# A change to a kernel

A Trainium2 kernel in Tile for eight cores. Each change is traced through the code before it is run; then its result is given, and at the end why.

## The inputs

From the reference program:

~~~python
kernel_name = 'mk_conv_preact_d2_conv_nchw512_8159a9'
_drawn_inputs = setup_float32
def setup_float32(seed: int = 0):
    np.random.seed(seed)
    _w = jnp.asarray
    def _rec_inputs():
        import jax
        import jax.numpy as jnp
        _gk = jax.random.key(0)
        x = -0.0005207 + 1.001 * jax.random.normal(jax.random.fold_in(_gk, 1), (1, 512, 64, 64), jnp.float32)
        return x
    x = _rec_inputs()
    def _L0_conv_setup():
        import jax, jax.numpy as jnp
        import numpy as np
        HEADS = 8
        def _conv1x1(x, w, gain):
            return jnp.einsum('bcxy,oc->boxy', x, w * gain)
        key = jax.random.key(0)
        ks = jax.random.split(key, 5)
        B, C, H, W = (1, 512, 64, 64)
        dim_inner = 512
        fmap = jax.random.normal(ks[0], (B, C, H, W), jnp.float32)
        wq = jax.random.normal(ks[1], (dim_inner, C), jnp.float32)
        wk = jax.random.normal(ks[2], (dim_inner, C), jnp.float32)
        wv = jax.random.normal(ks[3], (dim_inner, C), jnp.float32)
        wo = jax.random.normal(ks[4], (C, dim_inner), jnp.float32)
        return {'fmap': fmap, 'wq': wq, 'wk': wk, 'wv': wv, 'wo': wo}
    _L0_conv_all = _L0_conv_setup()
    _L0_conv_in = {k: v for k, v in _L0_conv_all.items() if k in ('wq', 'wk', 'wv', 'wo', )}
    del _L0_conv_all
    def _L1_conv_setup():
        import jax, jax.numpy as jnp
        import numpy as np
        SCOPE = 63
        IN_CHANNELS = 512
        DAMP = 0.12
        STD = 8.0
        def _mexican_hat(scope, damping, std):
            x = jnp.arange(scope, dtype=jnp.float32) - (scope - 1) / 2.0
            norm = damping * (2.0 / (jnp.sqrt(3.0 * std) * np.pi ** 0.25))
            k = norm * (1.0 - (x / std) ** 2) * jnp.exp(-x ** 2 / (2.0 * std ** 2))
            return k[None, None, :]
        def _pad_roll(k, in_channels, scope):
            pad_left = (in_channels - scope) // 2
            pad_right = in_channels - scope - pad_left
            padded = jnp.concatenate([jnp.zeros((pad_left,), k.dtype), k, jnp.zeros((pad_right,), k.dtype)])
            return jnp.roll(padded, in_channels // 2 + 1)
        key = jax.random.key(0)
        activations = jax.random.normal(key, (32, IN_CHANNELS, 56, 56), dtype=jnp.float32)
        inhibition_filter = _mexican_hat(SCOPE, DAMP, STD)
        return {'activations': activations, 'inhibition_filter': inhibition_filter}
    _L1_conv_all = _L1_conv_setup()
    _L1_conv_in = {k: v for k, v in _L1_conv_all.items() if k in ('inhibition_filter', )}
    del _L1_conv_all
    return {
        "x": x,
        "L0_conv_wq": _L0_conv_in["wq"],
        "L0_conv_wk": _L0_conv_in["wk"],
        "L0_conv_wv": _L0_conv_in["wv"],
        "L0_conv_wo": _L0_conv_in["wo"],
        "L1_conv_inhibition_filter": _L1_conv_in["inhibition_filter"],
    }
def setup_float32(seed=0):
    import zlib
    import numpy as np
    out = dict(_drawn_inputs(seed))
    spreads = {}
    factors = {}
    for name, (base, spread) in spreads.items():
        noise = np.random.default_rng([zlib.crc32(name.encode()), seed]).standard_normal(out[name].shape)
        drawn = base * np.exp(spread * noise) if base else spread * noise
        out[name] = jnp.asarray(drawn.astype(out[name].dtype))
    for name, factor in factors.items():
        out[name] = (out[name] * factor).astype(out[name].dtype)
    return out
def setup_inputs():
    return {k: jnp.asarray(v).astype(jnp.bfloat16) for k, v in setup_float32(0).items()}
~~~

## The kernel

This version passes the check below. Lines that stand in the diff are not repeated here, as marked.

~~~python
import numpy as np
import ml_dtypes
from concourse import mybir, bass
from concourse.kernels.custom_comms.operand import get_peer_info
from concourse.libnrt import ArmIdentity
BF = mybir.dt.bfloat16
F32 = mybir.dt.float32
ALL = [list(range(8))]
AF = mybir.ActivationFunctionType
ALU = mybir.AluOpType
AX = mybir.AxisListType
ET = mybir.EngineType
GAIN = 1.0 / float(np.sqrt(512.0))
EPS = 1e-5
NT = 8
SAFE = 200.0
CORE = ("core_a", "core_b", "hbm")
def input_shard_spec():
    return {
        "L0_conv_wq": (CORE, None),
        "L0_conv_wk": (CORE, None),
        "L0_conv_wv": (CORE, None),
    }
_PA = {}
def _logical_to_pa(l):
    if not _PA:
        for k in range(128):
            a = ArmIdentity(k, n=128)
            _PA[a.logical] = a.pa
    return _PA[l]
def _consts():
    p = np.arange(128)
    g1 = (p[:, None] // 32 == np.arange(4)[None, :]) / 32.0
    k8 = np.zeros((128, 4, 2))
    for g in range(32):
# ... lines 36 to 42 stand in the diff
    for t in range(8):
        sel8[t, t, :] = 1.0
    c = np.concatenate([g1, k8.reshape(128, 8), q32, gm2, sel2, sel8.reshape(128, 1024)], axis=1)
    return c.astype(np.float32)
def kernel(tc, ins, outs):
    nc = tc.nc
    x = ins["x"].rearrange("b c h w -> (b c) (h w)")
    of = outs[0].rearrange("b c h w -> (b c) (h w)")
    wq, wk, wv, wo = (ins["L0_conv_" + n] for n in ("wq", "wk", "wv", "wo"))
    filt = ins["L1_conv_inhibition_filter"]
    consts = nc.inline_tensor(_consts(), name="constf")
    ident_d = nc.inline_tensor(np.eye(128).astype(ml_dtypes.bfloat16), name="constb")
    with (
        tc.sbuf_pool(name="sb", bufs=1) as sb,
        tc.sbuf_pool(name="pp", bufs=24) as pp,
        tc.sbuf_pool(name="wk", bufs=2) as wkp,
        tc.tile_pool(name="dr", bufs=1, space=bass.MemoryType.DRAM) as dr,
        tc.psum_pool(name="ps", bufs=2) as ps_s,
        tc.psum_pool(name="pa", bufs=1) as ps_a,
        tc.psum_pool(name="pm", bufs=2) as ps_m,
    ):
        ct = sb.tile([128, 1300], F32, name="ct")
        G1, K8, Q32 = ct[:, 0:4], ct[0:32, 4:12], ct[0:32, 12:140]
        GM2, SEL2 = ct[:, 140:148], ct[0:8, 148:276]
        sel8 = ct[0:8, 276:1300].rearrange("r (t i) -> r t i", t=8)
        ident = sb.tile([128, 128], BF, name="ident")
        wqk_sb = sb.tile([128, 512], BF, name="wqk_sb")
        wv_sb = sb.tile([64, 512], BF, name="wv_sb")
        wo_sb = sb.tile([128, 4, 512], BF, name="wo_sb")
        woT = sb.tile([64, 8, 512], BF, name="woT")
        xs = sb.tile([128, 2048], BF, name="xs")
        xbig = sb.tile([128, NT * 2048], BF, name="xbig")
        xt = [xbig[:, t * 2048:(t + 1) * 2048].rearrange("p (k f) -> p k f", k=4) for t in range(NT)]
        big = [xbig[:, m * 4096:(m + 1) * 4096].rearrange("p (r f) -> p r f", r=8) for m in range(4)]
# ... lines 77 to 84 stand in the diff
        um = sb.tile([128, 256], mybir.dt.uint8, name="um")
        zero = sb.tile([128, 256], BF, name="zero")
        oh8 = sb.tile([64, 8, 8], F32, name="oh8")
        mx = sb.tile([128, NT, 8], F32, name="mx")
        flag = sb.tile([1, 1], mybir.dt.int32, name="flag")
        Vr = sb.tile([128, 32, 64], BF, name="Vr")
        AAr = sb.tile([8, 2, 2, 128], F32, name="AAr")
        kT = [sb.tile([128, 2, 128], BF, name=f"kT{t}") for t in range(NT)]
        Vp = [sb.tile([128, 4, 65], BF, name=f"Vp{t}") for t in range(NT)]
# ... lines 94 to 100 stand in the diff
        Tt = sb.tile([128, 384], BF, name="Tt")
        scr = dr.tile([128, 512], BF, name="scr")
        gst = sb.tile([32, 2], F32, name="gst")
# ... lines 104 to 150 stand in the diff
                    nc.tensor.transpose(pw[:, k, :], wqk_sb[:, k * 128:(k + 1) * 128], ident[:])
                for k in range(4):
# ... lines 153 to 158 stand in the diff
                    nc.vector.bn_stats(st1[:, i, :], xs[:, i * 512:(i + 1) * 512])
                nc.vector.bn_aggr(mv1[:], st1[:])
                nc.vector.scalar_tensor_tensor(mv1[:, 1:2], mv1[:, 0:1], mv1[:, 0:1], mv1[:, 1:2], ALU.mult, ALU.add)
                pg = ps_m.tile([128, 512], F32, name="pg", tag="misc")
                nc.tensor.matmul(pg[0:4, 0:2], G1, mv1[:], start=True, stop=True)
# ... lines 164 to 215 stand in the diff
                        nc.gpsimd.tensor_tensor(box["ks"][:], kT[t][:], kT[t][:], ALU.mult)
                    def v_mm():
                        box["v"] = ps_m.tile([128, 512], F32, name="pvv", tag="misc")
                        v = box["v"]
                        for jb in range(4):
                            for k in range(4):
                                nc.tensor.matmul(v[:, jb * 64:(jb + 1) * 64], xt[t][:, k, jb * 128:(jb + 1) * 128],
                                                 wS[:, k, 128:192], start=(jb == 0 and k == 0), stop=(k == 3),
                                                 skip_group_check=True)
                    def aa_mm():
                        v = box["v"]
                        for jb in range(4):
                            nc.tensor.matmul(v[:, 256 + jb:257 + jb], box["qs"][:, jb * 128:(jb + 1) * 128],
                                             ones2[0:64, 0:1], start=False, stop=True, skip_group_check=True)
                        for g in range(2):
                            nc.tensor.matmul(v[:, 260 + 2 * g:262 + 2 * g], box["ks"][:, g, :], ones2[:],
                                             start=False, stop=True, skip_group_check=True)
                        w = wkp.tile([128, 4], F32, name="wj")
                        nc.scalar.activation(w[:], v[:, 256:260], AF.Exp, scale=-0.125)
                        nc.vector.tensor_tensor(Vp[t][:, :, 0:64], v[:, 0:256].rearrange("p (j d) -> p j d", d=64),
                                                w[:].unsqueeze(2).broadcast_to([128, 4, 64]), ALU.mult)
                        nc.vector.tensor_copy(Vp[t][:, :, 64], w[:])
                        nc.vector.tensor_copy(mx[:, t, :], v[:, 256:264])
                    return [(1050, qk_mm), (600, v_mm), (150, aa_mm)]
                P = {}
                acc = {}
                def QK(b, t, g):
                    s = ps_s.tile([128, 2, 512], F32, name="S", tag="S")
                    for h in range(2):
                        r = slice(64 * h, 64 * h + 64)
                        nc.tensor.matmul(s[:, h, :], kT[t][r, g, :], qT[b][r, :], start=True, stop=True)
                    pt = pp.tile([128, 2, 512], BF, name="P", tag="P")
                    nc.scalar.activation(pt[:], s[:], AF.Exp, scale=0.25)
                    P[(b, t, g)] = pt
                def AV(b, t, g):
                    if b not in acc:
                        acc[b] = [ps_a.tile([128, 512], F32, name=f"acc{h}", tag=f"acc{h}") for h in range(2)]
                    pt = P.pop((b, t, g))
                    first = (t == 0 and g == 0)
                    last = (t == NT - 1 and g == 1)
                    for e in range(2):
                        jb = 2 * g + e
                        for i in range(4):
                            for h in range(2):
                                r = slice(64 * h, 64 * h + 64)
                                nc.tensor.matmul(acc[b][h][:, i * 65:(i + 1) * 65], pt[r, e, i * 128:(i + 1) * 128],
                                                 Vp[t][r, jb, :], start=(first and e == 0 and i == 0),
                                                 stop=(last and e == 1), skip_group_check=True)
                def finish(b):
# ... lines 265 to 272 stand in the diff
                    nc.vector.tensor_tensor(on[:], so[:, :, 0:64], rc[:].unsqueeze(2).broadcast_to([128, 4, 64]), ALU.mult)
                    if b < 3:
                        nc.vector.copy_predicated(on[:].rearrange("p i d -> p (i d)"), um[:], zero[:])
                    def tr():
                        p = ps_m.tile([64, 512], BF, name="ptr", tag="misc")
                        for i in range(4):
                            nc.tensor.transpose(p[:, i * 128:(i + 1) * 128], on[:, i, :], ident[:])
                        nc.vector.scalar_tensor_tensor(oT[b][:], p[:], bv[:], slowT[:, b * 512:(b + 1) * 512],
                                                       ALU.subtract, ALU.add)
                        cc.remote_dma_broadcast_einops(rx[b][:], oT[b][:], remote_sem=s_a2a[b],
                                                       rearrange="R d (S u) -> S d R u")
                        cc.wait_inc(s_a2a[b], 16, acquire=[rx[b][:]])
                    return tr
                def proj(b):
                    p = ps_m.tile([128, 4, 64], F32, name="py", tag="misc")
                    for m in range(4):
                        for h in range(8):
# ... lines 290 to 298 stand in the diff
                        for h in range(8):
                            nc.tensor.transpose(p[:, h, :], wo_sb[:, m, h * 64:(h + 1) * 64], ident[:])
                        nc.vector.tensor_copy(woT[:, :, m * 128:(m + 1) * 128], p[:])
                    return (600, f, None)
                def range_flag():
                    mr = wkp.tile([128, 1], BF, name="mr")
                    nc.vector.tensor_reduce(mr[:], mx[:].rearrange("p t c -> p (t c)"), AX.X, ALU.max)
                    p = ps_m.tile([128, 512], F32, name="pfl", tag="misc")
                    nc.tensor.matmul(p[0:1, 0:128], mr[:], ident[:], start=True, stop=True)
                    m1 = wkp.tile([1, 1], F32, name="m1")
                    nc.vector.tensor_reduce(m1[:], p[0:1, 0:128], AX.X, ALU.max)
                    nc.vector.tensor_scalar(flag[:], m1[:], SAFE, None, ALU.is_le)
                def true_max_path():
                    safe = nc.values_load(flag[0:1, 0:1], engines=[ET.PE, ET.Activation, ET.DVE], min_val=0, max_val=1)
                    with tc.If(safe == 0):
                        paa = ps_m.tile([8, 512], F32, name="paa", tag="misc")
                        for t in range(NT):
                            sq = wkp.tile([64, 512], F32, name="sqf")
                            nc.vector.tensor_tensor(sq[:], qT[t][0:64, :], qT[t][0:64, :], ALU.mult)
                            nc.tensor.matmul(paa[:], oh8[:, t, :], sq[:], start=(t == 0), stop=(t == NT - 1))
                        nc.vector.tensor_scalar(AAr[:].rearrange("r g e j -> r (g e j)"), paa[:], -0.5, None, ALU.mult)
                        for t in range(NT):
                            v = ps_m.tile([128, 4, 64], F32, name="pvs", tag="misc")
                            for jb in range(4):
                                for k in range(4):
                                    nc.tensor.matmul(v[:, jb, :], xt[t][:, k, jb * 128:(jb + 1) * 128],
                                                     wS[:, k, 128:192], start=(jb == 0 and k == 0), stop=(k == 3),
                                                     skip_group_check=True)
                            nc.vector.tensor_copy(Vr[:, t * 4:(t + 1) * 4, :], v[:])
                        def logits(i, t):
                            s = ps_s.tile([128, 2, 512], F32, name="Ss", tag="S")
                            for e in range(2):
                                r = slice(64 * e, 64 * e + 64)
                                nc.tensor.matmul(s[:, e, 0:256], qTa[r, i * 128:(i + 1) * 128],
                                                 kT[t][r, :, :].rearrange("d g j -> d (g j)"), start=True, stop=False)
                                nc.tensor.matmul(s[:, e, 0:256].rearrange("p (g j) -> p g j", g=2),
                                                 sel8[:, t, :], AAr[:, :, e, :], start=False, stop=True)
                            return s
                        for i in range(32):
                            mc = wkp.tile([128, NT], F32, name="mc")
                            for t in range(NT):
                                s = logits(i, t)
                                nc.vector.tensor_reduce(mc[:, t:t + 1], s[:, :, 0:256], AX.XY, ALU.max)
                            nm = wkp.tile([128, 1], F32, name="nm")
                            nc.vector.tensor_reduce(nm[:], mc[:], AX.X, ALU.max)
                            nc.vector.tensor_scalar(nm[:], nm[:], -0.25, None, ALU.mult)
                            sums = wkp.tile([128, NT], F32, name="sums")
                            ac = ps_m.tile([128, 64], F32, name="acs", tag="misc")
                            for t in range(NT):
                                s = logits(i, t)
                                pt = wkp.tile([128, 2, 2, 128], BF, name="pts")
                                nc.scalar.activation(pt[:].rearrange("p e g j -> p e (g j)"), s[:, :, 0:256], AF.Exp,
                                                     scale=0.25, bias=nm[:], accum_out=sums[:, t:t + 1])
                                pq = ps_m.tile([128, 4, 128], BF, name="pqs", tag="misc")
                                for c in range(4):
                                    nc.tensor.transpose(pq[:, c, :], pt[:, c % 2, c // 2, :], ident[:])
                                pj = wkp.tile([128, 4, 128], BF, name="pjs")
                                nc.vector.tensor_copy(pj[:], pq[:])
                                for c in range(4):
                                    nc.tensor.matmul(ac[:], pj[:, c, :], Vr[:, t * 4 + c, :],
                                                     start=(t == 0 and c == 0), stop=(t == NT - 1 and c == 3))
                            rs = wkp.tile([128, 1], F32, name="rs")
                            nc.vector.tensor_reduce(rs[:], sums[:], AX.X, ALU.add)
                            nc.vector.reciprocal(rs[:], rs[:])
                            os_ = wkp.tile([128, 64], BF, name="os")
                            nc.vector.tensor_scalar(os_[:], ac[:], rs[:], None, ALU.mult)
                            po = ps_m.tile([64, 128], BF, name="pos", tag="misc")
                            nc.tensor.transpose(po[:], os_[:], ident[:])
                            nc.vector.tensor_copy(slowT[:, i * 128:(i + 1) * 128], po[:])
                        nc.vector.memset(qTa[:], 0.0)
                        for t in range(NT):
                            nc.vector.memset(Vp[t][:, :, 0:64], 0.0)
                            nc.vector.memset(Vp[t][:, :, 64:65], 1.0)
                        nc.vector.memset(um[:], 1)
                seq = [(0, 0), (0, 1), (1, 0), (1, 1)]
                for t in range(2, NT):
                    seq += [(0, t), (1, t)]
                for b in range(2, NT):
                    seq += [(b, t) for t in range(NT)]
                steps = [(b, t, g) for b, t in seq for g in range(2)]
                avq = [(b, t, g) for b in range(NT) for t in range(NT) for g in range(2)]
                fill = []
                for t in range(NT):
                    fill += [(c, f, (t, i)) for i, (c, f) in enumerate(qkv_pieces(t))]
                fill += [wo_piece(m) for m in range(4)]
                delayed = []
                guarded = []
                ran = set()
                step_of = {}
                def pop_fill():
                    c, f, key = fill.pop(0)
                    f()
                    ran.add(key)
                    return c
                def run_av(n):
                    b, t, g = avq.pop(0)
                    AV(b, t, g)
                    if t == NT - 1 and g == 1:
                        tr = finish(b)
                        delayed.append((n + 2, 300, tr))
                        delayed.append((n + 9, 1300, lambda: proj(b)))
                pop_fill()
                bud = 0
                guard_at = None
                for n, (b, t, g) in enumerate(steps):
                    while (max(b, t), 0) not in ran:
                        bud -= pop_fill()
                    if guard_at is None and (NT - 1, 2) in ran:
                        range_flag()
                        guard_at = n + 4
                    if guard_at == n:
                        true_max_path()
                        guarded.append(n)
                    QK(b, t, g)
                    step_of[(b, t, g)] = n
                    bud = min(bud + 620, 1400)
                    while bud > 0:
                        if delayed and delayed[0][0] <= n:
                            _, c, f = delayed.pop(0)
                            f()
                            bud -= c
                        elif fill and (fill[0][2] is None or fill[0][2][0] <= max(t, 0) + 2) and not (
                                fill[0][2] is None and len(avq) and step_of.get(avq[0], n) <= n - 12):
                            bud -= pop_fill()
                        elif avq and step_of.get(avq[0], 10 ** 9) <= n - 2 and (avq[0][1], 2) in ran and (
                                guarded or avq[0] != (0, NT - 1, 1)):
                            run_av(n)
                            bud -= 300
                        else:
                            break
                n = len(steps)
                while avq:
# ... lines 431 to 463 stand in the diff
                        info = get_peer_info(arm.pa, base)
                        for m in range(4):
                            cc.remote_dma(big[m][:, r, :], own[:, m, :], remote_sem=s_out[m], pid=base.pnc,
                                          routing_id=base.rid, dma_engine_mask=info.peer_dma_mask)
                    else:
                        cnt = 0
                        cc.wait_entry_barrier(synchronizes=[big[0]])
# ... lines 471 to 478 stand in the diff
~~~

## The check

Each version is built for the chip and then run in the instruction-level simulator with its race detector on. The run must end, and the outputs must be finite and agree with the reference within bounds. A version can fail by a data race, a semaphore race, a deadlock, NaN or inf, wrong values, a read of memory that it has not written, or a refusal by the build. The simulator fills memory that was never written with NaN and refuses most reads of bytes that still belong to an earlier tile. Tile gives a tile its slot at its first write; tiles of one tag take their slots in the order in which the code first writes them, while other ready work may be reordered; a deadlock over slots is found when the kernel is built. The race detector takes semaphore waits and drains, with what follows from them, as order. Queue order serves between TensorE's matmuls and transposes, except in the row-tile case below; on another engine it does not order a compute instruction's write after an earlier compute instruction's read, whatever the distance. It also counts as data races, when nothing orders them, two engines on one PSUM bank and 32-partition quadrant, reads included; two matmuls from different row tiles of one tiling mode into one bank and quadrant; and two Pool instructions in which different Q7 cores both read or both write the same 16 partitions, the cores being counted from each operand's start partition. A wait on an engine's compute instruction covers its earlier compute instructions. Most reads of SBUF or PSUM bytes last written under another tensor's name are refused, padding included.

## Change 1, to the kernel above

~~~diff
--- before.py
+++ after.py
@@ -36,7 +36,7 @@
         k8[g, g // 8, :] = 1.0
     q32 = np.zeros((128, 128))
     q32[:32] = (np.arange(32)[:, None] % 8) == (p[None, :] // 16)
-    gm2 = (p[:, None] // 16 == np.arange(8)[None, :]) / 128.0
+    gm2 = (p[:, None] // 16 == np.arange(8)[None, :]) / 65536.0
     sel2 = np.zeros((128, 128))
     sel2[:8] = np.arange(8)[:, None] == (p[None, :] // 16)
     sel8 = np.zeros((128, 8, 128))
@@ -77,8 +77,11 @@
         xres = sb.tile([128, 4, 512], BF, name="xres")
         wT = sb.tile([128, 4, 192], BF, name="wT")
         wS = sb.tile([128, 4, 192], BF, name="wS")
-        bqk = sb.tile([128, 1], F32, name="bqk")
         bv = sb.tile([64, 1], F32, name="bv")
+        epsg = sb.tile([128, 1], F32, name="epsg")
+        nbqk = sb.tile([128, 1], F32, name="nbqk")
+        fr2 = sb.tile([128, 512], BF, name="fr2")
+        gate = dr.tile([1, 2], F32, name="gate")
         qTa = sb.tile([128, NT * 512], BF, name="qTa")
         qT = [qTa[:, t * 512:(t + 1) * 512] for t in range(NT)]
         slowT = sb.tile([64, NT * 512], BF, name="slowT")
@@ -94,7 +97,8 @@
         oT = [sb.tile([64, 512], BF, name=f"oT{t}") for t in range(NT)]
         rx = [sb.tile([64, 8, 64], BF, name=f"rx{t}") for t in range(NT)]
         x2 = sb.tile([128, 4, 512], F32, name="x2")
-        xn2 = sb.tile([128, 4, 512], BF, name="xn2")
+        x2b = sb.tile([128, 4, 512], BF, name="x2b")
+        Ts = sb.tile([128, 4, 384], BF, name="Ts")
         own = sb.tile([128, 4, 512], BF, name="own")
         ones2 = sb.tile([128, 2], BF, name="ones2")
         fr = sb.tile([128, 512], BF, name="fr")
@@ -104,47 +108,42 @@
         gmine = sb.tile([4, 2], F32, name="gmine")
         gst2 = sb.tile([8, 8, 8], F32, name="gst2")
         gmine2 = sb.tile([8, 8], F32, name="gmine2")
-        st2 = sb.tile([128, 4, 8, 6], F32, name="st2")
+        s12 = sb.tile([128, NT, 4, 2], F32, name="s12")
+        s12p = sb.tile([128, 4, 2], F32, name="s12p")
         epst = sb.tile([128, 1], F32, name="epst")
-        nc.scalar.preload_act_table_set("natural_log_exp_and_others")
-        with tc.manual_schedule(engines={ET.PE, ET.Activation, ET.DVE, ET.SP}):
-            pid = nc.partition_id()
-            nc.sync.dma_start(out=wqk_sb[0:64, :], in_=wq[:, :])
-            nc.sync.dma_start(out=wqk_sb[64:128, :], in_=wk[:, :])
-            nc.sync.dma_start(out=wv_sb[:], in_=wv[:, :])
-            nc.sync.dma_start(out=ident[:], in_=ident_d[:, :])
-            nc.sync.dma_start(out=ct[:, 0:276], in_=consts[:, 0:276])
-            xv = x.rearrange("c (h f) -> (c h) f", h=2)
-            for i in range(4):
-                nc.sync.dma_start(out=xs[:, i * 512:(i + 1) * 512],
-                                  in_=xv[bass.ds(pid * 128, 128), i * 512:(i + 1) * 512])
-            xk = x.rearrange("(k p) (c t u) -> t p k c u", p=128, c=8, t=8)
-            for t in range(NT):
-                for k in range(4):
-                    nc.sync.dma_start(out=xt[t][:, k, :].rearrange("p (c u) -> p c u", c=8), in_=xk[t, :, k])
-            nc.sync.dma_start(out=wo_sb[:], in_=wo.rearrange("(m p) f -> p m f", p=128))
-            nc.sync.dma_start(out=ct[0:8, 276:1300], in_=consts[0:8, 276:1300])
-            nc.sync.dma_start(out=xres[:], in_=x.rearrange("(k p) f -> p k f", p=128)[:, :, bass.ds(pid * 512, 512)])
-            nc.gpsimd.memset(fr[:], 0.0)
-            nc.gpsimd.memset(ones2[:], 0.0)
-            nc.gpsimd.memset(ones2[0:64, 0:1], 1.0)
-            nc.gpsimd.memset(ones2[64:128, 1:2], 1.0)
-            nc.gpsimd.memset(epst[:], EPS)
-            nc.gpsimd.memset(slowT[:], 0.0)
-            nc.gpsimd.memset(um[:], 0)
-            nc.gpsimd.memset(zero[:], 0.0)
-            nc.gpsimd.memset(oh8[:], 0.0)
-            for t in range(NT):
-                nc.gpsimd.memset(oh8[:, t, t:t + 1], 1.0)
-            nc.sync.dma_start(out=fr[:, 224:287], in_=filt.rearrange("a b f -> (a b) f").to_broadcast([128, 63]))
-            nc.sync.dma_start(out=scr[:], in_=fr[:])
-            sap = scr[:]
-            nc.sync.dma_start(out=Tt[:], in_=bass.AP(sap.tensor, sap.offset + 127, [[511, 128], [1, 384]]))
-            with tc.collective(replica_groups=ALL, shared_outs=[gst[:], gst2[:]] + [r[:] for r in rx] + [xbig[:]],
-                               sems=14) as cc:
-                s_gn1, s_gn2 = cc.sems[0], cc.sems[1]
-                s_a2a = cc.sems[2:10]
-                s_out = cc.sems[10:14]
+        with tc.collective(replica_groups=ALL, shared_outs=[gst[:], gst2[:]] + [r[:] for r in rx] + [xbig[:]],
+                           sems=14) as cc:
+            s_gn1, s_gn2 = cc.sems[0], cc.sems[1]
+            s_a2a = cc.sems[2:10]
+            s_out = cc.sems[10:14]
+            with tc.manual_schedule(engines={ET.PE, ET.Activation, ET.DVE, ET.SP, ET.Pool}):
+                apid = nc.scalar.partition_id()
+                xv = x.rearrange("c (h f) -> (c h) f", h=2)
+                for i in range(4):
+                    nc.scalar.dma_start(out=xs[:, i * 512:(i + 1) * 512],
+                                        in_=xv[bass.ds(apid * 128, 128), i * 512:(i + 1) * 512])
+                nc.scalar.preload_act_table_set("natural_log_exp_and_others")
+                nc.gpsimd.memset(fr[:], 0.0)
+                nc.gpsimd.memset(ones2[:], 0.0)
+                nc.gpsimd.memset(ones2[0:64, 0:1], 1.0)
+                nc.gpsimd.memset(ones2[64:128, 1:2], 1.0)
+                nc.gpsimd.memset(epst[:], EPS)
+                nc.gpsimd.memset(epsg[:], EPS * 512.0)
+                nc.sync.dma_start(out=wqk_sb[0:64, :], in_=wq[:, :])
+                nc.sync.dma_start(out=wqk_sb[64:128, :], in_=wk[:, :])
+                nc.sync.dma_start(out=wv_sb[:], in_=wv[:, :])
+                nc.sync.dma_start(out=ident[:], in_=ident_d[:, :])
+                nc.sync.dma_start(out=ct[:, 0:276], in_=consts[:, 0:276])
+                xk = x.rearrange("(k p) (c t u) -> t p k c u", p=128, c=8, t=8)
+                def load_chunk(t):
+                    for k in range(4):
+                        nc.sync.dma_start(out=xt[t][:, k, :].rearrange("p (c u) -> p c u", c=8), in_=xk[t, :, k])
+                load_chunk(0)
+                warm = ps_s.tile([128, 2, 512], F32, name="warm", tag="S")
+                def warm_pe(n, wide=512):
+                    for _ in range(n):
+                        nc.tensor.matmul(warm[:, 0, 0:wide], fr[:, 0:128], fr[:, 0:wide], start=True, stop=True)
+                warm_pe(8)
                 pw = ps_m.tile([128, 4, 128], BF, name="pw", tag="misc")
                 pv = ps_m.tile([128, 4, 64], BF, name="pv", tag="misc")
                 for k in range(4):
@@ -153,6 +152,7 @@
                     nc.tensor.transpose(pv[:, k, :], wv_sb[:, k * 128:(k + 1) * 128], ident[0:64, 0:64])
                 nc.scalar.copy(wT[:, :, 0:128], pw[:])
                 nc.scalar.copy(wT[:, :, 128:192], pv[:])
+                warm_pe(4)
                 st1 = wkp.tile([128, 4, 6], F32, name="st1")
                 mv1 = wkp.tile([128, 2], F32, name="mv1")
                 for i in range(4):
@@ -164,52 +164,78 @@
                 nc.vector.tensor_copy(gmine[:], pg[0:4, 0:2])
                 cc.remote_dma_broadcast_einops(gst[:], gmine[:], remote_sem=s_gn1, repeat="R g f -> S (R g) f")
                 cc.wait_inc(s_gn1, 16, acquire=[gst[:]])
-                def rstd_of(ms, tag):
+                warm_pe(8)
+                nc.sync.dma_start(out=gate[:], in_=gst[0:1, :])
+                for t in range(1, NT):
+                    load_chunk(t)
+                nc.sync.dma_start(out=wo_sb[:], in_=wo.rearrange("(m p) f -> p m f", p=128))
+                nc.sync.dma_start(out=ct[0:8, 276:1300], in_=consts[0:8, 276:1300])
+                pid = nc.sync.partition_id()
+                nc.sync.dma_start(out=xres[:],
+                                  in_=x.rearrange("(k p) f -> p k f", p=128)[:, :, bass.ds(pid * 512, 512)])
+                nc.sync.dma_start(out=fr2[:, 224:287], in_=filt.rearrange("a b f -> (a b) f").to_broadcast([128, 63]))
+                nc.sync.dma_start(out=scr[:], in_=fr2[:])
+                sap = scr[:]
+                nc.sync.dma_start(out=Tt[:], in_=bass.AP(sap.tensor, sap.offset + 127, [[511, 128], [1, 384]]))
+                nc.gpsimd.memset(fr2[:], 0.0)
+                nc.gpsimd.memset(slowT[:], 0.0)
+                nc.gpsimd.memset(um[:], 0)
+                nc.gpsimd.memset(zero[:], 0.0)
+                nc.gpsimd.memset(oh8[:], 0.0)
+                for t in range(NT):
+                    nc.gpsimd.memset(oh8[:, t, t:t + 1], 1.0)
+                def var_of(ms, tag):
                     var = wkp.tile([128, 4], F32, name="var" + tag)
                     m2 = wkp.tile([128, 4], F32, name="m2" + tag)
-                    r = sb.tile([128, 4], F32, name="rstd" + tag)
                     nc.vector.tensor_tensor(m2[:], ms[:, :, 0], ms[:, :, 0], ALU.mult)
                     nc.vector.tensor_tensor(var[:], ms[:, :, 1], m2[:], ALU.subtract)
                     nc.vector.tensor_scalar_max(var[:], var[:], 0.0)
-                    nc.scalar.activation(m2[:], var[:], AF.Ln, bias=epst[:])
-                    nc.scalar.activation(r[:], m2[:], AF.Exp, scale=-0.5)
-                    return r
+                    return var, m2
                 gk = wkp.tile([32, 4, 2], F32, name="gk")
                 nc.vector.tensor_tensor(gk[:], K8.rearrange("g (k s) -> g k s", s=2),
                                         gst[:].unsqueeze(1).broadcast_to([32, 4, 2]), ALU.mult)
                 pg2 = ps_m.tile([128, 512], F32, name="pg2", tag="misc")
                 nc.tensor.matmul(pg2[:, 0:8], Q32, gk[:].rearrange("g k s -> g (k s)"), start=True, stop=True)
+                warm_pe(6)
                 ms1 = sb.tile([128, 4, 2], F32, name="ms1")
                 nc.vector.tensor_copy(ms1[:].rearrange("p k s -> p (k s)"), pg2[:, 0:8])
-                r1 = rstd_of(ms1, "1")
-                for k in range(4):
-                    nc.vector.tensor_scalar(wS[:, k, :], wT[:, k, :], r1[:, k:k + 1], GAIN, ALU.mult, ALU.mult)
+                var1, lv1 = var_of(ms1, "1")
+                r1 = sb.tile([128, 4], F32, name="r1")
+                nc.scalar.activation(lv1[:], var1[:], AF.Ln, bias=epsg[:], scale=512.0)
+                nc.scalar.activation(r1[:], lv1[:], AF.Exp, scale=-0.5)
                 mh = sb.tile([128, 4, 2], BF, name="mh")
                 nc.vector.tensor_copy(mh[:, :, 0], ms1[:, :, 0])
                 nc.vector.tensor_tensor(mh[:, :, 1], ms1[:, :, 0], mh[:, :, 0], ALU.subtract)
+                pq0 = ps_m.tile([128, 512], F32, name="pqk", tag="misc")
                 pb = ps_m.tile([128, 512], F32, name="pb", tag="misc")
                 for k in range(4):
+                    nc.vector.tensor_scalar(wS[:, k, :], wT[:, k, :], r1[:, k:k + 1], None, ALU.mult)
                     nc.tensor.matmul(pb[:, 0:2], wS[:, k, 0:128], mh[:, k, :], start=(k == 0), stop=(k == 3))
+                    nc.tensor.matmul(pq0[:], wS[:, k, 0:128], xt[0][:, k, :], start=(k == 0), stop=(k == 3))
                 for k in range(4):
                     nc.tensor.matmul(pb[0:64, 4:6], wS[:, k, 128:192], mh[:, k, :], start=False, stop=(k == 3),
                                      skip_group_check=True)
-                bb = wkp.tile([128, 8], F32, name="bb")
-                nc.vector.tensor_copy(bb[:, 0:2], pb[:, 0:2])
-                nc.vector.tensor_copy(bb[0:64, 4:6], pb[0:64, 4:6])
-                nc.vector.tensor_tensor(bqk[:], bb[:, 0:1], bb[:, 1:2], ALU.add)
-                nc.vector.tensor_tensor(bv[:], bb[0:64, 4:5], bb[0:64, 5:6], ALU.add)
+                nc.vector.tensor_reduce(nbqk[:], pb[:, 0:2], AX.X, ALU.add, negate=True)
                 def qkv_pieces(t):
                     box = {}
                     def qk_mm():
-                        box["p"] = ps_m.tile([128, 512], F32, name="pqk", tag="misc")
-                        for k in range(4):
-                            nc.tensor.matmul(box["p"][:], wS[:, k, 0:128], xt[t][:, k, :], start=(k == 0), stop=(k == 3))
-                        p = box["p"]
-                        nc.vector.tensor_scalar(qT[t][0:64, :], p[0:64, :], bqk[0:64, :], None, ALU.subtract)
+                        if t == 0:
+                            p = pq0
+                        else:
+                            p = ps_m.tile([128, 512], F32, name="pqk", tag="misc")
+                            for k in range(4):
+                                nc.tensor.matmul(p[:], wS[:, k, 0:128], xt[t][:, k, :], start=(k == 0), stop=(k == 3))
                         pk = p[64:128, :].rearrange("p (a b j) -> p a b j", b=2, j=128)
-                        nc.vector.tensor_scalar(kT[t][0:64], pk[:, :, 0, :], bqk[64:128, :], None, ALU.subtract)
-                        nc.vector.tensor_scalar(kT[t][64:128], pk[:, :, 1, :], bqk[64:128, :], None, ALU.subtract)
-                        nc.vector.tensor_copy(qT[t][64:128, :], qT[t][0:64, :])
+                        nc.vector.tensor_scalar(qT[t][0:64, :], p[0:64, :], nbqk[0:64, :], None, ALU.add)
+                        if t == 0:
+                            nc.scalar.activation(qT[t][64:128, :], p[0:64, :], AF.Identity, bias=nbqk[0:64, :])
+                            nc.vector.tensor_scalar(kT[t][0:64], pk[:, :, 0, :], nbqk[64:128, :], None, ALU.add)
+                            nc.scalar.activation(kT[t][64:128], pk[:, :, 1, :], AF.Identity, bias=nbqk[64:128, :])
+                            nc.vector.tensor_reduce(bv[:], pb[0:64, 4:6], AX.X, ALU.add)
+                        else:
+                            nc.vector.tensor_scalar(kT[t][0:64], pk[:, :, 0, :], nbqk[64:128, :], None, ALU.add)
+                            nc.vector.tensor_scalar(kT[t][64:128], pk[:, :, 1, :], nbqk[64:128, :], None, ALU.add)
+                            nc.vector.tensor_copy(qT[t][64:128, :], qT[t][0:64, :])
                         box["qs"] = wkp.tile([64, 512], BF, name="qsq")
                         nc.gpsimd.tensor_tensor(box["qs"][:], qT[t][0:64, :], qT[t][0:64, :], ALU.mult)
                         box["ks"] = wkp.tile([128, 2, 128], BF, name="ksq")
@@ -265,8 +291,7 @@
                     a0, a1 = acc.pop(b)
                     so = wkp.tile([128, 4, 65], F32, name="so")
                     sof = so[:].rearrange("p i d -> p (i d)")
-                    nc.vector.tensor_copy(sof, a0[:, 0:260])
-                    nc.vector.tensor_tensor(sof, sof, a1[:, 0:260], ALU.add)
+                    nc.vector.tensor_tensor(sof, a0[:, 0:260], a1[:, 0:260], ALU.add)
                     rc = wkp.tile([128, 4], F32, name="rc")
                     nc.vector.reciprocal(rc[:], so[:, :, 64])
                     on = wkp.tile([128, 4, 64], BF, name="on")
@@ -290,9 +315,19 @@
                             nc.tensor.matmul(p[:, m, :], woT[:, h, m * 128:(m + 1) * 128], rx[b][:, h, :],
                                              start=(m == 0 and h == 0), stop=(h == 7), skip_group_check=True)
                     sl = slice(b * 64, b * 64 + 64)
-                    nc.vector.scalar_tensor_tensor(x2[:, :, sl], p[:], GAIN, xres[:, :, sl], ALU.mult, ALU.add)
                     for m in range(4):
-                        nc.vector.bn_stats(st2[:, m, b, :], x2[:, m, sl])
+                        nc.vector.scalar_tensor_tensor(x2[:, m, sl], p[:, m, :], GAIN, xres[:, m, sl], ALU.mult, ALU.add,
+                                                       accum_out=s12[:, b, m, 0:1])
+                        jk = wkp.tile([128, 64], F32, name="junk", tag=f"junk{m}")
+                        if b == NT - 1:
+                            nc.scalar.activation(jk[:], x2[:, m, sl], AF.Square, accum_out=s12[:, b, m, 1:2])
+                        else:
+                            nc.vector.scalar_tensor_tensor(jk[:], x2[:, m, sl], 1.0, x2[:, m, sl], ALU.mult, ALU.mult,
+                                                           accum_out=s12[:, b, m, 1:2])
+                    nc.gpsimd.tensor_copy(x2b[:, :, sl], x2[:, :, sl])
+                    if b == NT - 2:
+                        nc.vector.tensor_reduce(s12p[:].rearrange("p m s -> p (m s)"),
+                                                s12[:, 0:NT - 1].rearrange("p b m s -> p (m s) b"), AX.X, ALU.add)
                 def wo_piece(m):
                     def f():
                         p = ps_m.tile([64, 8, 128], BF, name="pwo", tag="misc")
@@ -431,33 +466,39 @@
                     run_av(n)
                 for _, _, f in delayed:
                     f()
-                mv2 = wkp.tile([128, 4, 2], F32, name="mv2")
-                for m in range(4):
-                    nc.vector.bn_aggr(mv2[:, m, :], st2[:, m, :, :])
-                t2 = wkp.tile([128, 4], F32, name="t2")
-                nc.vector.tensor_tensor(t2[:], mv2[:, :, 0], mv2[:, :, 0], ALU.mult)
-                nc.vector.tensor_tensor(mv2[:, :, 1], mv2[:, :, 1], t2[:], ALU.add)
                 ph = ps_m.tile([128, 512], F32, name="ph", tag="misc")
-                nc.tensor.matmul(ph[0:8, 0:8], GM2, mv2[:].rearrange("p k s -> p (k s)"), start=True, stop=True)
+                nc.tensor.matmul(ph[0:8, 0:8], GM2, s12p[:].rearrange("p k s -> p (k s)"), start=True, stop=False)
+                nc.tensor.matmul(ph[0:8, 0:8], GM2, s12[:, NT - 1].rearrange("p k s -> p (k s)"), start=False, stop=True)
                 nc.vector.tensor_copy(gmine2[:], ph[0:8, 0:8])
                 cc.remote_dma_broadcast_einops(gst2[:], gmine2[:], remote_sem=s_gn2, repeat="R g f -> S g R f")
                 cc.wait_inc(s_gn2, 16, acquire=[gst2[:]])
                 ph2 = ps_m.tile([128, 512], F32, name="ph2", tag="misc")
-                nc.tensor.matmul(ph2[:, 0:64], SEL2, gst2[:].rearrange("g r f -> g (r f)"), start=True, stop=True)
+                for r in range(8):
+                    nc.tensor.matmul(ph2[:, 0:8], SEL2, gst2[:, r, :], start=(r == 0), stop=(r == 7))
                 ms2 = sb.tile([128, 4, 2], F32, name="ms2")
-                nc.vector.tensor_reduce(ms2[:].rearrange("p k s -> p (k s)"),
-                                        ph2[:, 0:64].rearrange("p (r f) -> p f r", f=8), AX.X, ALU.add)
-                r2 = rstd_of(ms2, "2")
-                for m in range(4):
-                    nc.vector.tensor_scalar(xn2[:, m, :], x2[:, m, :], ms2[:, m, 0:1], r2[:, m:m + 1],
-                                            ALU.subtract, ALU.mult)
+                nc.vector.tensor_copy(ms2[:].rearrange("p k s -> p (k s)"), ph2[:, 0:8])
+                var2, lv2 = var_of(ms2, "2")
+                r2 = sb.tile([128, 4], F32, name="r2")
+                nc.scalar.activation(lv2[:], var2[:], AF.Ln, bias=epst[:])
+                nc.scalar.activation(r2[:], lv2[:], AF.Exp, scale=-0.5)
+                mb2 = sb.tile([128, 4], BF, name="mb2")
+                nc.vector.tensor_copy(mb2[:], ms2[:, :, 0])
+                for n in (0, 3, 1, 2):
+                    nc.vector.tensor_scalar(Ts[:, n, :], Tt[:], r2[:, n:n + 1], None, ALU.mult)
+                pbias = ps_s.tile([128, 2, 512], F32, name="pbias", tag="S")
+                bias = sb.tile([128, 4], F32, name="bias")
                 for m in range(4):
                     pc = ps_m.tile([128, 512], F32, name="pc", tag="misc")
                     for i, l in enumerate((0, 1, -1)):
-                        nc.tensor.matmul(pc[:], Tt[:, 128 + 128 * l:256 + 128 * l], xn2[:, (m - l) % 4, :],
-                                         start=(i == 0), stop=(i == 2))
-                    nc.vector.tensor_tensor(own[:, m, :], pc[:], x2[:, m, :], ALU.add)
-                for arm in tc.SwitchCoreId([ET.Pool, ET.SP, ET.DVE], n=128):
+                        n = (m - l) % 4
+                        w = Ts[:, n, 128 + 128 * l:256 + 128 * l]
+                        nc.tensor.matmul(pbias[:, 0, m:m + 1], w, mb2[:, n:n + 1], start=(m == 0 and i == 0), stop=(i == 2),
+                                         skip_group_check=True)
+                        nc.tensor.matmul(pc[:], w, x2b[:, n, :], start=(i == 0), stop=(i == 2))
+                    nc.vector.tensor_copy(bias[:, m:m + 1], pbias[:, 0, m:m + 1])
+                    nc.vector.scalar_tensor_tensor(own[:, m, :], pc[:], bias[:, m:m + 1], x2[:, m, :],
+                                                   ALU.subtract, ALU.add)
+                for arm in tc.SwitchCoreId([ET.Pool, ET.SP], n=128):
                     r = arm.logical % 8
                     base = _logical_to_pa(arm.logical - r)
                     if r != 0:
@@ -471,8 +512,17 @@
                         for q in range(1, 8):
                             info = get_peer_info(_logical_to_pa(arm.logical + q), arm.pa)
                             cnt += bin(info.peer_dma_mask).count("1")
-                        for m in range(4):
-                            nc.vector.tensor_copy(big[m][:, 0, :], own[:, m, :])
+                        def put_own(m):
+                            nc.sync.dma_start(out=of[m * 128:(m + 1) * 128, 0:512], in_=own[:, m, :])
+                        def put_big(m):
                             cc.wait_inc(s_out[m], cnt, acquire=[big[m]])
-                            nc.sync.dma_start(out=of[m * 128:(m + 1) * 128, :],
-                                              in_=big[m].rearrange("p r f -> p (r f)"))
+                            nc.sync.dma_start(out=of[m * 128:(m + 1) * 128, 512:4096],
+                                              in_=big[m][:, 1:8, :].rearrange("p r f -> p (r f)"))
+                        put_own(0)
+                        put_own(1)
+                        put_big(0)
+                        put_own(2)
+                        put_big(1)
+                        put_own(3)
+                        put_big(2)
+                        put_big(3)
~~~

### Trace

1. Hunks in the diff's order.
 - `gm2` divisor goes from 128 to 65536.
 - Tiles: `bqk` goes; `epsg`, `nbqk`, `fr2` [128,512] BF and DRAM `gate` come. `xn2` becomes `x2b`; `Ts` is new. `st2` becomes `s12`, `s12p`.
 - Prologue: the collective opens first, Pool joins the manual schedule, loads are reordered behind `gate`, `warm` matmuls use tag S, the filter goes through `fr2` instead of `fr`.
 - Group-norm 1: `rstd_of` becomes `var_of`; `epsg`, scale 512; `pq0` is accumulated beside `pb`, both tag misc.
 - `qk_mm`: a special case for t = 0, with ScalarE Identity.
 - `finish`: one add of `a0` and `a1`.
 - `proj`: accumulator outputs into `s12`, Pool copy to `x2b`.
 - Tail: two `ph` matmuls, eight `ph2` matmuls, scaled `Ts`, `pbias` on tag S.
 - Output: own block stored directly, `big[m][:, 1:8, :]` after the wait.

2. `gm2` and the statistics. The old form averaged means over each 512-element row and then over 16 channels and 8 cores: 16 * 8 = 128. The new `s12` holds sums over 512 columns per core, so the divisor is 128 * 512 = 65536. `s12p` sums b = 0..6 and the second matmul adds b = 7. The eight `ph2` matmuls sum the r axis that the old reduce summed. The numbers agree.

3. Group-norm 1 scale. `Ln(512*var + 512*EPS)` then `Exp(-0.5 *)` gives rstd/sqrt(512) = rstd * GAIN. `epsg` is memset to `EPS * 512.0` first. `wS` drops the second multiplier accordingly. `nbqk` is the negated sum of the two `pb` columns and is added, replacing a subtract. This closes.

4. Warm matmuls. Does `warm_pe(8)` read initialised bytes? `nc.gpsimd.memset(fr[:], 0.0)` is written above it, over all 512 columns, and `wide` is 512. `warm` spans two banks and each matmul writes one bank. Nothing reads it, and its slot returns before two later S tiles need it. This closes.

5. `pq0` and `pb`. Tag misc has two slots. The first-write order is `pw`, `pv`, `pg`, `pg2`, `pq0`, `pb`. Within k = 0, `pb` is written first and `pq0` second; they take the slots left by `pg` and `pg2`, whose readers `gmine` and `ms1` are earlier. Neither group shares a bank, so `start=True` on each clears only its own. The `pb[0:64, 4:6]` group uses `start=False` after the clear of that bank, on disjoint columns, so it overwrites first. The last reader of `pb` is the `bv` reduce in `qk_mm` for t = 0, before `pvv` is written. This closes.

6. t = 0 on ScalarE: `nc.scalar.activation(qT[t][64:128, :], p[0:64, :], ...)` and DVE reads share a bank. Tile serialises two engines on one bank within a tensor. This closes.

7. The filter path, in code order:
 `nc.sync.dma_start(out=fr2[:, 224:287], ...)`
 `nc.sync.dma_start(out=scr[:], in_=fr2[:])`
 `nc.sync.dma_start(out=Tt[:], ...)`
 `nc.gpsimd.memset(fr2[:], 0.0)`
 Who writes `fr2` columns 0..223 and 287..511 before the second line reads all 512? The declaration writes nothing; the memsets in the opening block name `fr`, `ones2`, `epst` and `epsg`, not `fr2`. The only full write is the fourth line, after both DMAs. Could the memset run early on the Pool queue? Tile tracks the dependencies in the order traced: the memset overwrites bytes read by the `scr` DMA, so it is a write after a read and waits for it. The reordering freedom covers ready work only. In the old code `memset(fr)` stood before the filter DMA; the move lost that.

8. Do those bytes matter? `Tt[p, j]` is flat element 127 + 511p + j of `scr`, that is row p, column 127 - p + j. For p = 0 the columns are 127..510, for p = 64 they are 63..446, for p = 127 they are 0..383. Only 63 of the 384 in each row lie in 224..286, so 321 of each row come from never-written bytes, which the simulator holds as NaN. `Ts` multiplies them, `pc` and `pbias` sum them, and `own` takes them. The fault is on every schedule and every core. The bytes are not an earlier tile's: `sb` has one slot per tile.

9. `finish`: `nc.vector.tensor_tensor(sof, a0[:, 0:260], a1[:, 0:260], ALU.add)`. Both inputs are `ps_a` tiles in PSUM. The Trainium skill's PSUM page allows a VectorE instruction one tensor input from PSUM; given two, trn2 reads the second as zeros with no error. So the accumulator of the odd partition half would be dropped from both numerator and denominator, a second fault. Whether the builder refuses it is not shown; the chip reports nothing. The old copy-then-add avoided it.

10. `proj`: `scalar_tensor_tensor(x2[:, m, sl], p[:, m, :], GAIN, xres..., accum_out=...)` has one PSUM input, which is legal. `x2b` is copied by Pool from SBUF, which is legal. `s12p` is reduced at b = 6 when b = 0..6 have been written in order. This closes.

11. Tail. `pbias` uses one bank; `start` is true only at m = 0, i = 0, and later columns are disjoint and find their bits clear. DVE reads of column m alternate with TensorE writes in that bank; Tile serialises them. `Ts` order 0, 3, 1, 2 covers all four. The bias subtracts mean times the scaled weight, which matches the old normalise-then-convolve form algebraically.

12. Output. `big[m][:, 1:8, :]` skips block 0, which is now stored from `own` straight to columns 0:512 of `of`. The stores are disjoint and cover 4096 columns. The wait count `cnt` is formed as before. The lines of the other arms are unchanged.

13. Deadlock through the Pool queue: the `fr2` memset waits for the `scr` DMA, which sits on SP behind `gate`, which waits for `gst`. The broadcast that fills `gst` is traced ahead of that memset. No cycle appears in the printed lines.

14. Weighing. The `fr2` read is certain: 449 of 512 columns are read before any write, early in the run, and its NaN would reach every output if the read itself were let through. The double PSUM operand comes later in the run; a refusal at build would precede it, but no printed rule establishes one. The forecast is a failure through a read of never-written memory, with NaN as its visible form if the read is not reported itself.

Verdict before the run: it reads memory that it has not written, or goes out of bounds (chance of passing: 3 in 100).

### Result

The version was refused by the build.

~~~text
AssertionError: tensor_tensor: in0 and in1 cannot both be in PSUM; an instruction reads at most one non-scalar input from PSUM (copy one to SBUF first)
~~~

## Trying a fix

Step 9 found the fault. The message's in0 and in1 are `a0[:, 0:260]` and `a1[:, 0:260]` in `finish`, both `ps_a` tiles; one must be copied to SBUF first. The same build would next meet step 7's fault: `fr2` is cleared only after `scr` has read it, so that memset must come first.

~~~diff
--- before.py
+++ after.py
@@ -174,9 +174,9 @@
                 nc.sync.dma_start(out=xres[:],
                                   in_=x.rearrange("(k p) f -> p k f", p=128)[:, :, bass.ds(pid * 512, 512)])
+                nc.gpsimd.memset(fr2[:], 0.0)
                 nc.sync.dma_start(out=fr2[:, 224:287], in_=filt.rearrange("a b f -> (a b) f").to_broadcast([128, 63]))
                 nc.sync.dma_start(out=scr[:], in_=fr2[:])
                 sap = scr[:]
                 nc.sync.dma_start(out=Tt[:], in_=bass.AP(sap.tensor, sap.offset + 127, [[511, 128], [1, 384]]))
-                nc.gpsimd.memset(fr2[:], 0.0)
                 nc.gpsimd.memset(slowT[:], 0.0)
                 nc.gpsimd.memset(um[:], 0)
@@ -292,5 +292,6 @@
                     so = wkp.tile([128, 4, 65], F32, name="so")
                     sof = so[:].rearrange("p i d -> p (i d)")
-                    nc.vector.tensor_tensor(sof, a0[:, 0:260], a1[:, 0:260], ALU.add)
+                    nc.vector.tensor_copy(sof, a0[:, 0:260])
+                    nc.vector.tensor_tensor(sof, sof, a1[:, 0:260], ALU.add)
                     rc = wkp.tile([128, 4], F32, name="rc")
                     nc.vector.reciprocal(rc[:], so[:, :, 64])
~~~

The add now has one PSUM input, and no other printed VectorE instruction has two. All 512 columns of `fr2` are zero before the filter lands in 224..286, and the DMA into `scr` follows both writes. The memset waits for nothing on SP, so it closes no cycle. What remains is what the refusal hid: SBUF space with `Ts`, `fr2` and the junk tiles, and the new Pool order. A pass is likely. Chance of passing: 77 in 100.

The patched version passed the check.

The run confirms that the copy clears the refusal and that the patched version passes; it was not run on a chip. The patch cures both faults and gives up only the single-instruction add. No run tested the `fr2` hunk alone; the opening memset block would serve too. "The same build would next meet step 7's fault" is false: the unwritten read would be met in the simulated run, after the build.

## Why change 1 failed

The Trainium skill's PSUM page limits a VectorE instruction to one tensor input from PSUM; the message shows that the builder refuses a second. The check is made as the instruction is built, so the first call of `finish` is enough and no timing enters. Before the change, `nc.vector.tensor_copy(sof, a0[:, 0:260])` kept the add within the limit.

The second fault has its own rule: a DMA out of a tile needs all the bytes it reads written earlier in the code, since Tile makes a memset traced after the read wait for it. Before the change, `nc.gpsimd.memset(fr[:], 0.0)` stood ahead of the filter DMA.

On a chip. The build refuses this version, so no program exists and nothing reaches a chip.

The trace in hindsight. Step 9 found the line and the rule, then wrote "Whether the builder refuses it is not shown", and step 14 ranked it behind the unwritten read. Taken unchecked was that an operand beyond the hardware's limit would get past the build. The check lists a refusal by the build among the ways to fail, and any refusal comes before any simulated read; the removed `tensor_copy` showed how the code kept to the limit. A refusal by the build belonged ahead of the read of unwritten memory.

Steps 7 and 8 hold on recount: 512 - 63 = 449 columns of `fr2` unwritten, and 384 - 63 = 321 such values in each row of `Tt`. That fault stands in the refused version, but no run showed its outcome. The patched version lacks it, since the memset of `fr2` now precedes the filter DMA. Step 5 gives the first-write order as `pq0`, then `pb`; the k = 0 matmuls write `pb` first, as its next sentence says, and its conclusion is not affected.

To carry over. When a change merges a PSUM-to-SBUF copy into the VectorE instruction that follows, check the pool of each tensor input; two from PSUM break the one-input limit, and a refusal by the build ranks ahead of any fault met in the run.
